# A change to a kernel

A Trainium2 kernel in raw Bass. Each change is traced through the code before it is run; then its result is given, and at the end why.

## The inputs

The reference program's inputs, by name, type and shape:

~~~text
L0_attn_emb: float32 [8, 256, 128]
L0_attn_W1: float32 [128, 128]
L0_attn_W2: float32 [128, 128]
L0_attn_W3: float32 [128, 128]
L0_attn_Wo: float32 [128, 128]
L0_ffn_Wqkv: float32 [6, 128, 3072]
L0_ffn_q_scale: float32 [6, 64]
L0_ffn_k_scale: float32 [6, 64]
L0_ffn_Wo: float32 [6, 1024, 128]
L0_ffn_ln_g: float32 [6, 128]
L0_ffn_ln_b: float32 [6, 128]
L0_ffn_W1: float32 [6, 128, 682]
L0_ffn_b1: float32 [6, 682]
L0_ffn_W2: float32 [6, 341, 128]
L0_ffn_b2: float32 [6, 128]
L0_c: float32 [8, 128]
L0_wmod: float32 [128, 768]
~~~

## The kernel

This version passes the check below. Parts that the changes do not touch are left out, as marked.

~~~python
from contextlib import ExitStack
import concourse.bass as bass
from concourse import mybir
ACT = mybir.ActivationFunctionType
ALU = mybir.AluOpType
AX = mybir.AxisListType
F32 = mybir.dt.float32
BF16 = mybir.dt.bfloat16
F32R = mybir.dt.float32r
P = 128
B, N, E = 8, 256, 128
T = B * N
DEPTH = 6
AH, AD = 8, 16
AG = E // AD
AW = 32
AT = N // AH
H, D = 16, 64
INNER = H * D
W = 32
SPAN = 96
U = N // P
HC = H // 2
VD = D + 1
ON = 66
OW = 96
HID = 341
HT = [(0, 128), (128, 128), (256, HID - 256)]
CH = 512
NC = T // CH
HP = N + 1
NEG = -1e30
CREDIT = 4
C_ID, C_MEAN, C_SUM2, C_MASK, C_ROPE, C_ROPE1 = 0, 128, 256, 384, 384 + 2 * SPAN, 384 + 2 * SPAN + 2 * 4 * D
C_END = C_ROPE1 + AG * AT
L_G, L_B, L_B2, L_BA, L_BG, L_END = 0, 1, 2, 3, 6, 9
def build(nc, xT, w1s, w2s, w3T, woT, cT, wmod, wqkv, scales, wo, params, w1, w2, consts, out):
    with ExitStack() as ctx:
        def sb(name, shape, dt=F32):
            return ctx.enter_context(nc.sbuf_tensor(name, shape, dt))
        def sem(name):
            return ctx.enter_context(nc.semaphore(name))
# ... lines 43 to 76 left out
        def take(at, *shape):
            n = 1
            for s in shape:
                n *= s
            assert at + n <= 15 * 1024
            v = arena[:, at:at + n]
            if len(shape) == 2:
                v = v.rearrange("p (a b) -> p a b", a=shape[0])
            elif len(shape) == 3:
                v = v.rearrange("p (a b c) -> p a b c", a=shape[0], b=shape[1])
            return v
# ... lines 88 to 122 left out
        ps = ctx.enter_context(nc.psum_tensor("ps", [P, 8, 512], F32))
        def pair_of_banks(g):
            return ps[:, 2 * g:2 * g + 2, :]
# ... lines 126 to 131 left out
        f_lower f_upper f_mean f_centred f_squared f_var f_log f_rstd f_normed f_scaled
        f_gate_up f_value_up f_gated f_prod f_down f_done
        w_high w_split rope_ready x_staged x_high x_split q_proj k_proj v_proj squared roped
        normed guarded logged inverted rope_added q_scaled k_scaled q_turned k_turned q_copied k_copied v_copied
# ... lines 136 to 139 left out
        def ln_tensor(pe, src, ready, k):
            for c in range(NC):
                ready(pe, c)
                pe.matmul(ps[:, c, :], mean_w, src[:, c, :], start=True, stop=True).then_inc(s["ln_mean"], 1)
            for c in range(NC):
                pe.wait_ge(s["ln_squared"], NC * k + c + 1)
                pe.matmul(ps[:, 4 + c, :], mean_w, ln_sq[:, c, :], start=True, stop=True).then_inc(s["ln_var"], 1)
        def ln_vector(dve, src, k):
            for c in range(NC):
                dve.wait_ge(s["ln_mean"], NC * k + c + 1)
                dve.tensor_tensor(ln_xc[:, c, :], src[:, c, :], ps[:, c, :], ALU.subtract)\
                   .then_inc(s["ln_centred"], 1)
            for c in range(NC):
                dve.wait_ge(s["ln_rstd"], NC * k + c + 1)
                dve.wait_ge(s["ln_centred"], NC * k + c + 1)
                dve.tensor_tensor(ln_xc[:, c, :], ln_xc[:, c, :], ln_r[:, c, :], ALU.mult)\
                   .then_inc(s["ln_normed"], 1)
        def ln_scalar(act, k):
            for c in range(NC):
                act.wait_ge(s["ln_centred"], NC * k + c + 1)
                act.activation(ln_sq[:, c, :], ln_xc[:, c, :], ACT.Square).then_inc(s["ln_squared"], 1)
            for c in range(NC):
                act.wait_ge(s["ln_var"], NC * k + c + 1)
                act.activation(ln_r[:, c, :], ps[:, 4 + c, :], ACT.Ln, bias=1e-5).then_inc(s["ln_log"], 1)
                act.wait_ge(s["ln_log"], NC * k + c + 1)
                act.activation(ln_r[:, c, :], ln_r[:, c, :], ACT.Exp, scale=-0.5).then_inc(s["ln_rstd"], 1)
        x1_c = x1[:, :].rearrange("p (c t) -> p c t", c=NC)
        credited = """
        f_lower f_upper f_mean f_centred f_squared f_var f_log f_rstd f_normed f_scaled
        f_gate_up f_value_up f_gated f_prod f_down f_done
        w_high w_split rope_ready x_staged x_high x_split q_proj k_proj v_proj squared roped
        normed guarded logged inverted rope_added q_scaled k_scaled q_turned k_turned q_copied k_copied v_copied
# ... lines 172 to 177 left out
        def snap(engine, value):
            return value if isinstance(value, int) else engine.snap(value)
        block = ctx.enter_context(nc.Block())
        @block.sync
        def _(sp):
# ... lines 183 to 190 left out
            with sp.Fori(0, DEPTH) as layer:
# ... lines 192 to 197 left out
                sp.dma_start(wo_sb[:, :, :], wo[layer, :, :].rearrange("(c p) e -> p c e", p=P))\
                  .then_inc(s["w_a_loaded"], 16)
                sp.wait_ge(s["f_done"], CREDIT + NC * layer)
                sp.dma_start(w1_sb[:, :], w1[layer, :, :]).then_inc(s["w_f_loaded"], 16)
                sp.dma_start(w2_sb[:, 0:2, :], w2[layer, 0:256, :].rearrange("(c p) e -> p c e", p=P))\
# ... lines 203 to 215 left out
            def rotate(pair, m):
                n = 2 * pair + m
                for j in range(2):
                    pool.wait_ge(s["roped"], CREDIT + 4 * n + 2 * j + 2)
                    pool.tensor_tensor(t_cos[:, j, :], t_cos[:, j, :], t_sin[:, j, :], ALU.add)\
                        .then_inc(s["rope_added"], 1)
                pool.wait_ge(s["inverted"], CREDIT + n + 1)
                pool.wait_ge(s["rope_added"], CREDIT + 2 * n + 2)
                k = t_cos[:, 1, :].rearrange("p (h d) -> p h d", h=H)
                pool.tensor_tensor(k, k, rnorm[:, H:2 * H].unsqueeze(2).to_broadcast([P, H, D]), ALU.mult)\
                    .then_inc(s["k_scaled"], 1)
            def tables(layer):
                pool.wait_ge(s["w_s_loaded"], 16 * layer + 16)
                pool.wait_ge(s["rope_added"], CREDIT + 32 * layer)
                for m in range(U):
                    pool.tensor_tensor(rope[:, m, :, :],
                                       cst[:, C_ROPE + 4 * D * m:C_ROPE + 4 * D * (m + 1)]
                                       .rearrange("p (k d) -> p k d", k=4), scl[:, :, :], ALU.mult)
                pool.drain().then_inc(s["rope_ready"], 1)
            def split_weights(layer):
                pool.wait_ge(s["w_high"], CREDIT + layer + 1)
                pool.tensor_tensor(wqkv_lo[:, :], wqkv_sb[:, :], wqkv_hi[:, :].bitcast(F32), ALU.subtract)\
                    .then_inc(s["w_split"], 1)
            def layer_body(layer, more):
                first = snap(pool, layer * B)
                with pool.Fori(0, B - 1) as b:
                    pair = pool.snap(first + b)
                    rotate(pair, 1)
                    rotate(pair + 1, 0)
                rotate(first + (B - 1), 1)
                if more:
                    split_weights(layer + 1)
                    tables(layer + 1)
                    rotate(first + B, 0)
# ... lines 250 to 256 left out
        def _(pe):
# ... lines 258 to 264 left out
            def x_ready(pe, c):
                pe.wait_ge(s["x_loaded"], 16)
# ... lines 267 to 280 left out
                                       a_h[:, CH * j:CH * j + CH], start=True, stop=True)
                    mm.then_inc(s["a_proj"], 1)
            for g in range(AG):
                pe.wait_ge(s["a_roped"], AG + g + 1)
                if g >= 2:
                    pe.wait_ge(s["a_k_ready"], g - 1)
                if g == 0:
                    pe.wait_ge(s["a_v_ready"], 16)
                pe.matmul(ps[:, 4 + g % 2, :], sum2_w, a_k[:, g, :], start=True, stop=True)\
                    .then_inc(s["a_summed"], 1)
            pe.wait_ge(s["a_k_ready"], AG)
            pe.wait_ge(s["a_roped"], 2 * AG)
            def a_scores(i, k, half):
                pe.wait_ge(s["a_staged"], 2 * i + 2)
                pe.wait_ge(s["a_exped"], CREDIT + 8 * i - 4 + 4 * half)
                for q in range(4):
                    j, c = 2 * half + q % 2, q // 2
                    mm = pe.matmul(ps[:, j, N * c:N * c + N], a_qs[32 * j:32 * j + 32, k, c, :],
                                   a_ks[32 * j:32 * j + 32, k, :], start=True, stop=True,
                                   tile_position=(32 * j, 0))
                mm.then_inc(s["a_scored"], 1)
            def a_turn(i, half):
                pe.wait_ge(s["a_exped"], CREDIT + 8 * i + 4 * half + 4)
                pe.wait_ge(s["a_pt_ready"], CREDIT + 2 * i + half)
                for q in range(4):
                    for kh in range(2):
                        mm = pe.transpose(ps[:, 4 + q // 2, P * (2 * (q % 2) + kh):][:, 0:P],
                                          a_p[:, 4 * half + q, P * kh:P * kh + P], ident)
                mm.then_inc(s["a_turned"], 1)
            def a_attend(i, k):
                pe.wait_ge(s["a_pt_ready"], CREDIT + 2 * i + 2)
                pe.wait_ge(s["a_v_staged"], i + 1)
                if not (isinstance(i, int) and i == 0):
                    pe.wait_ge(s["a_o_copied"], i)
                for c in range(2):
                    for kh in range(2):
                        for j in range(4):
                            mm = pe.matmul(ps[32 * j:32 * j + 32, 6, P * c:P * c + P], a_vs[:, k, j, kh, :],
                                           a_pt[:, 2 * j + c, kh, :], start=(kh == 0), stop=(kh == 1),
                                           tile_position=(0, 32 * j), skip_group_check=True)
                mm.then_inc(s["a_pv"], 1)
            def a_turn_o(i):
                pe.wait_ge(s["a_o_copied"], i + 1)
                pe.wait_ge(s["a_o_ready"], CREDIT + i)
                for c in range(2):
                    mm = pe.transpose(ps[:, 7, P * c:P * c + P], a_of[:, c, :], ident)
                mm.then_inc(s["a_o_turned"], 1)
            def a_step(i, k, before=True, more=True):
                a_turn(i, 0)
                if more:
                    a_scores(i + 1, 1 - k, 0)
                a_turn(i, 1)
                if more:
                    a_scores(i + 1, 1 - k, 1)
                if before:
                    a_turn_o(i - 1)
                a_attend(i, k)
            a_scores(0, 0, 0)
            a_scores(0, 0, 1)
            a_step(0, 0, before=False)
            a_step(1, 1)
            with pe.Fori(1, AH - 1) as two:
                a_step(pe.snap(2 * two), 0)
                a_step(pe.snap(2 * two + 1), 1)
            a_step(2 * AH - 2, 0)
            a_step(2 * AH - 1, 1, more=False)
            a_turn_o(2 * AH - 1)
            pe.wait_ge(s["a_o_ready"], CREDIT + 2 * AH)
            for b in range(B):
                for c in range(2):
                    mm = pe.matmul(ps[:, b // 2, N * (b % 2) + P * c:][:, 0:P],
                                   a_o[:, b // 2, c, b % 2, :, :].rearrange("p h d -> p (h d)"), a_wo,
                                   start=True, stop=True)
                if b % 2:
                    mm.then_inc(s["a_out_mm"], 1)
            def x1_chunk(pe, c):
                pe.wait_ge(s["x1_ready"], 2 * c + 2)
            ln_tensor(pe, x1_c, x1_chunk, 1)
            def q_k(pair, m):
                n = 2 * pair + m
                pe.wait_ge(s["x_split"], CREDIT + n + 1)
                for j, done in ((0, "q_proj"), (1, "k_proj")):
                    if j == 0:
                        pe.wait_ge(s["q_copied"], CREDIT + n)
                    else:
                        pe.wait_ge(s["k_copied"], CREDIT + 5 * pair + 3 * m)
                    project_in(m, j, 2 * j).then_inc(s[done], 1)
            def project_in(m, j, bank):
                for c in range(2):
                    w = slice(INNER * j + 512 * c, INNER * j + 512 * c + 512)
                    pe.matmul(ps[:, bank + c, :], x_lo[:, m, :], wqkv_hi[:, w], start=True, stop=False)
                for c in range(2):
                    w = slice(INNER * j + 512 * c, INNER * j + 512 * c + 512)
                    pe.matmul(ps[:, bank + c, :], x_hi[:, m, :], wqkv_lo[:, w], start=False, stop=False)
                    mm = pe.matmul(ps[:, bank + c, :], x_hi[:, m, :], wqkv_hi[:, w], start=False, stop=True)
                return mm
            def v(pair, m):
                n = 2 * pair + m
                pe.wait_ge(s["roped"], CREDIT + 4 * n + 2)
                pe.wait_ge(s["squared"], CREDIT + 2 * n + 2)
                project_in(m, 2, 0).then_inc(s["v_proj"], 1)
            def turn_q_k(pair, m, before=False):
                n = 2 * pair + m
                for j, ready, done in ((0, "q_scaled", "q_turned"), (1, "k_scaled", "k_turned")):
                    pe.wait_ge(s[ready], CREDIT + n + 1)
                    if j == 0:
                        pe.wait_ge(s["v_copied"], CREDIT + 7 * pair + 3 + 4 * m)
                    else:
                        pe.wait_ge(s["roped"], CREDIT + 4 * n + 4)
                        pe.wait_ge(s["squared"], CREDIT + 2 * n + 1)
                        if before:
                            pe.wait_ge(s["att_done"], CREDIT + n - 1)
                    for c in range(H // 2):
                        mm = pe.transpose(ps[:, 2 * j + c // 4, P * (c % 4):][:, 0:P],
                                          t_cos[:, j, P * c:P * c + P], ident)
                    mm.then_inc(s[done], 1)
            def scores(pair, m, groups=(0, 1)):
                n = 2 * pair + m
                pe.wait_ge(s["q_copied"], CREDIT + n + 1)
                pe.wait_ge(s["k_copied"], CREDIT + 5 * pair + 3 + 2 * m)
                for g in groups:
                    pe.wait_ge(s["o_copied" if g == 0 else "o_normed"], CREDIT + n * (1 + g))
                    for c in range(2):
                        pe.matmul(ps[:, 4 + 2 * g + c, 0:4 * SPAN], ident_bf[:, :],
                                  mask_bf[:, m, :, :].rearrange("p a b -> p (a b)"),
                                  start=True, stop=False, skip_group_check=True)
                        for hh in range(4):
                            h = HC * g + 2 * hh + c
                            r = D * c
                            for j in range(2):
                                mm = pe.matmul(ps[64 * j:64 * j + 64, 4 + 2 * g + c, SPAN * hh:SPAN * hh + SPAN],
                                               q_t[r:r + D, h // 2, 64 * j:64 * j + 64],
                                               k_t[r:r + D, m, h // 2, j, :],
                                               start=False, stop=(hh == 3), skip_group_check=True,
                                               tile_position=(r, 64 * j))
                    mm.then_inc(s["scored"], 1)
            def turn_p(pair, m):
                n = 2 * pair + m
                for g in range(2):
                    pe.wait_ge(s["exped"], CREDIT + 2 * n + g + 1)
                    pe.wait_ge(s["centred"], CREDIT + 2 * n + g + 1)
                    for hh in range(HC):
                        mm = pe.transpose(ps[0:SPAN, 4 + 2 * g + hh // 4, P * (hh % 4):][:, 0:P],
                                          s_sb[:, g, hh, :], ident)
                    mm.then_inc(s["p_turned"], 1)
            def attend(pair, m):
                n = 2 * pair + m
                pe.wait_ge(s["v_copied"], CREDIT + 7 * pair + 3 + 4 * m)
                for g in range(2):
                    pe.wait_ge(s["p_copied"], CREDIT + 2 * n + g + 1)
                    for hh in range(HC):
                        h = HC * g + hh
                        for j in range(2):
                            mm = pe.matmul(ps[64 * j:64 * j + 64, 4 + 2 * g + hh // 4, OW * (hh % 4):][:, 0:ON],
                                           p_t[0:SPAN, h, 64 * j:64 * j + 64],
                                           v_sb[0:SPAN, m, j, VD * h:VD * h + ON], start=True,
                                           stop=True, skip_group_check=True, tile_position=(0, 64 * j))
                    mm.then_inc(s["attended"], 1)
            def project(pair, m):
                n = 2 * pair + m
                pe.wait_ge(s["o_normed"], CREDIT + 2 * n + 2)
                for c in range(H // 2):
                    mm = pe.transpose(ps[:, 4 + c // 4, P * (c % 4):][:, 0:P], o_n[:, P * c:P * c + P], ident)
                mm.then_inc(s["o_turned"], 1)
            def project_out(n, bank, under=None):
                pe.wait_ge(s["o_copied"], CREDIT + n + 1)
                if bank == 2 and under:
                    pe.wait_ge(s["roped"], CREDIT + 4 * n + 12)
                    pe.wait_ge(s["squared"], CREDIT + 2 * n + 6)
                for c in range(H // 2):
                    mm = pe.matmul(ps[:, bank, 0:P], wo_sb[:, c, :], o_t[:, c, :], start=(c == 0),
                                   stop=(c == H // 2 - 1))
                mm.then_inc(s["projected"], 1)
            def step(pair, m, after, before=True):
                q_k(*after)
                scores(pair, m, (0,))
                v(*after)
                scores(pair, m, (1,))
                if before:
                    project_out(2 * pair + m - 1, 2, True)
                turn_p(pair, m)
                attend(pair, m)
                turn_q_k(*after, before=before)
                project(pair, m)
            def mean(layer, c):
                q = NC * layer + c
                pe.wait_ge(s["f_lower"], CREDIT + q + 1)
                pe.wait_ge(s["f_upper"], CREDIT + q + 1)
                pe.wait_ge(s["f_centred"], CREDIT + q - 1)
                pe.matmul(ps[:, c % 2, :], mean_w, f_x[:, c % 2, :], start=True, stop=True)\
                  .then_inc(s["f_mean"], 1)
            def variance(layer, c):
                q = NC * layer + c
                pe.wait_ge(s["f_squared"], CREDIT + q + 1)
                pe.wait_ge(s["f_log"], CREDIT + q - 1)
                pe.matmul(ps[:, 2 + c % 2, :], mean_w, f_sq[:, c % 2, :], start=True, stop=True)\
                  .then_inc(s["f_var"], 1)
            def last_step(layer, pair):
                scores(pair, 1)
                project_out(2 * pair, 2)
                mean(layer, 0)
                mean(layer, 1)
                turn_p(pair, 1)
                pe.wait_ge(s["att_done"], CREDIT + 2 * pair + 1)
                variance(layer, 0)
                variance(layer, 1)
                attend(pair, 1)
                mean(layer, 2)
                project(pair, 1)
                project_out(2 * pair + 1, 6)
                variance(layer, 2)
            def feed_forward(layer, more):
                first = NC * layer
                def gate_up(c, i):
                    at, size = HT[i]
                    k = 3 * c + i
                    pe.wait_ge(s["f_gated"], CREDIT + 3 * first + k - 1)
                    pe.matmul(ps[0:size, 4 + k % 2, :], w1_sb[:, HID + at:HID + at + size], f_xn[:, c, :],
                              start=True, stop=True).then_inc(s["f_gate_up"], 1)
                def value_up(c, i):
                    at, size = HT[i]
                    pe.wait_ge(s["f_prod"], CREDIT + 3 * first + 3 * c + i)
                    pe.matmul(ps[0:size, 6, :], w1_sb[:, at:at + size], f_xn[:, c, :],
                              start=True, stop=True).then_inc(s["f_value_up"], 1)
                def down(c, i):
                    at, size = HT[i]
                    pe.wait_ge(s["f_prod"], CREDIT + 3 * first + 3 * c + i + 1)
                    if i == 0:
                        pe.wait_ge(s["f_done"], CREDIT + first + c)
                    mm = pe.matmul(ps[:, 7, :], w2_sb[0:size, i, :], f_a[0:size, i, :],
                                   start=(i == 0), stop=(i == 2))
                    if i == 2:
                        mm.then_inc(s["f_down"], 1)
                pe.wait_ge(s["w_f_loaded"], 64 * layer + 64)
                for c in range(NC):
                    if c == 3 and more:
                        pe.wait_ge(s["w_split"], CREDIT + layer + 2)
                        pe.wait_ge(s["w_a_loaded"], 16 * layer + 32)
                        pe.wait_ge(s["f_centred"], CREDIT + first + NC)
                        pe.wait_ge(s["f_log"], CREDIT + first + NC)
                        q_k(layer * B + B, 0)
                    pe.wait_ge(s["f_scaled"], CREDIT + first + c + 1)
                    gate_up(c, 0)
                    gate_up(c, 1)
                    if c:
                        down(c - 1, 2)
                    else:
                        pe.wait_ge(s["att_done"], CREDIT + 16 * layer + 16)
                    value_up(c, 0)
                    if c == 3 and more:
                        v(layer * B + B, 0)
                    gate_up(c, 2)
                    value_up(c, 1)
                    down(c, 0)
                    value_up(c, 2)
                    down(c, 1)
                    if c == 0:
                        mean(layer, 3)
                    if c == 1:
                        variance(layer, 3)
                down(NC - 1, 2)
                if more:
                    turn_q_k(layer * B + B, 0)
            def layer_body(layer, more):
                first = snap(pe, layer * B)
                step(first, 0, (first, 1), before=False)
                step(first, 1, (first + 1, 0))
                with pe.Fori(1, B - 1) as b:
                    pair = pe.snap(first + b)
                    step(pair, 0, (pair, 1))
                    step(pair, 1, (pair + 1, 0))
                last = snap(pe, first + (B - 1))
                step(last, 0, (last, 1))
                last_step(layer, last)
                feed_forward(layer, more)
            pe.wait_ge(s["zeroed"], 3)
            pe.wait_ge(s["bf_ready"], 2)
            pe.wait_ge(s["w_split"], CREDIT + 1)
            pe.wait_ge(s["w_a_loaded"], 16)
            q_k(0, 0)
            v(0, 0)
            turn_q_k(0, 0)
            with pe.Fori(0, DEPTH - 1) as layer:
                layer_body(layer, True)
            layer_body(DEPTH - 1, False)
        @block.scalar
        def _(act):
            act.preload_act_table_set("natural_log_exp_and_others")
            act.wait_ge(s["mod_loaded"], 32)
            act.activation(a_sil, a_cT, ACT.Exp, scale=-1.0).then_inc(s["silu_e"], 1)
            act.wait_ge(s["mod_mm"], 1)
            act.activation(mod[:, :, :].rearrange("p k b -> p (k b)"), ps[:, 7, 0:6 * B], ACT.Copy)\
               .then_inc(s["mod_ready"], 1)
            ln_scalar(act, 0)
            def round_weights(layer):
                act.wait_ge(s["w_q_loaded"], 16 * layer + 16)
                act.wait_ge(s["v_proj"], CREDIT + 16 * layer)
                act.activation(wqkv_hi[:, :], wqkv_sb[:, :], ACT.Copy).then_inc(s["w_high"], 1)
            round_weights(0)
            act.wait_ge(s["a_v_mm"], 1)
            act.wait_ge(s["a_zeroed"], 1)
            for a in range(4):
                for r in range(4):
                    act.activation(a_v[32 * r:32 * r + 32, :, :, :, 0:AD]
                                   .rearrange("p j (u a) k d -> p (j u) a k d", a=4)[:, :, a, :, :],
                                   ps[32 * a:32 * a + 32, 4:8, :]
                                   .rearrange("p b (u k r d) -> p (b u) k r d", u=4, k=2, r=4)[:, :, :, r, :],
                                   ACT.Copy).then_inc(s["a_v_ready"], 1)
            for g in range(AG):
                act.wait_ge(s["a_summed"], g + 1)
                act.activation(a_k[:, g, :], ps[:, 4 + g % 2, :], ACT.Copy).then_inc(s["a_k_ready"], 1)
            def a_exps(i, half):
                act.wait_ge(s["a_negated"], 2 * i + half + 1)
                act.wait_ge(s["a_turned"], CREDIT + 2 * i - 1 + half)
                for q in range(4):
                    k = 4 * half + q
                    act.activation(a_p[:, k, :], ps[:, 2 * half + q // 2, N * (q % 2):][:, 0:N], ACT.Exp,
                                   bias=a_nmax[:, k:k + 1], scale=AH ** -0.5).then_inc(s["a_exped"], 1)
            def a_copy_p(i, half):
                act.wait_ge(s["a_turned"], CREDIT + 2 * i + half + 1)
                act.wait_ge(s["a_pv"], CREDIT + i)
                act.activation(a_pt[:, 4 * half:4 * half + 4, :, :].rearrange("p a b c -> p (a b c)"),
                               ps[:, 4:6, :].rearrange("p a b -> p (a b)"), ACT.Copy)\
                   .then_inc(s["a_pt_ready"], 1)
            def a_stage_v(i, k):
                act.wait_ge(s["a_pv"], CREDIT + i - 1)
                act.activation(a_vs[:, k, :, :, :].rearrange("p j k d -> p j (k d)"),
                               a_v[:, :, bass.ds(i, 1), :, :].rearrange("p j i k d -> p j (i k d)"), ACT.Copy)\
                   .then_inc(s["a_v_staged"], 1)
            def a_step(i, k, more=True):
                a_exps(i, 0)
                a_exps(i, 1)
                a_copy_p(i, 0)
                if more:
                    a_stage_v(i + 1, 1 - k)
                a_copy_p(i, 1)
            act.wait_ge(s["a_v_ready"], 16)
            a_stage_v(0, 0)
            a_step(0, 0)
            a_step(1, 1)
            with act.Fori(1, AH - 1) as two:
                a_step(act.snap(2 * two), 0)
                a_step(act.snap(2 * two + 1), 1)
            a_step(2 * AH - 2, 0)
            a_step(2 * AH - 1, 1, more=False)
            ln_scalar(act, 1)
            def squares(pair, m):
                n = 2 * pair + m
                act.wait_ge(s["k_proj"], CREDIT + n + 1)
                act.wait_ge(s["normed"], CREDIT + 2 * n)
                act.activation(sq[:, 1, :], pair_of_banks(1).rearrange("p a b -> p (a b)"),
                               ACT.Square).then_inc(s["squared"], 1)
                act.wait_ge(s["roped"], CREDIT + 4 * n + 2)
                act.activation(sq[:, 0, :], pair_of_banks(0).rearrange("p a b -> p (a b)"),
                               ACT.Square).then_inc(s["squared"], 1)
            def inverse_norms(pair, m):
                n = 2 * pair + m
                act.wait_ge(s["guarded"], CREDIT + n + 1)
                act.activation(norml[:, :], norm2[:, :], ACT.Ln, scale=2.0 ** 24).then_inc(s["logged"], 1)
                act.wait_ge(s["logged"], CREDIT + n + 1)
                act.wait_ge(s["q_scaled"], CREDIT + n)
                act.wait_ge(s["k_scaled"], CREDIT + n)
                act.activation(rnorm[:, :], norml[:, :], ACT.Exp, scale=-0.5, bias=8.317766166719343)\
                   .then_inc(s["inverted"], 1)
            def copy_q_k(pair, m):
                n = 2 * pair + m
                act.wait_ge(s["q_turned"], CREDIT + n + 1)
                act.wait_ge(s["scored"], CREDIT + 2 * n)
                act.activation(q_t.rearrange("p a b -> p (a b)"),
                               pair_of_banks(0).rearrange("p a b -> p (a b)"), ACT.Copy)\
                   .then_inc(s["q_copied"], 1)
                act.wait_ge(s["k_turned"], CREDIT + n + 1)
                src = pair_of_banks(1).rearrange("p a (b c) -> p (a b) c", b=4)
                act.activation(k_t[:, m, :, :, 0:64], src.rearrange("p b (j k) -> p b j k", j=2), ACT.Copy)\
                   .then_inc(s["k_copied"], 1)
                act.activation(k_t[:, m, :, 1, 64:SPAN], src[:, :, 32:64], ACT.Copy).then_inc(s["k_copied"], 1)
                if m == 0:
                    act.activation(k_t[:, 1, :, 0, 64:SPAN], src[:, :, P - W:P], ACT.Copy)\
                       .then_inc(s["k_copied"], 1)
            def copy_v(pair, m, parts):
                if 0 in parts:
                    act.wait_ge(s["v_proj"], CREDIT + 2 * pair + m + 1)
                    act.wait_ge(s["attended"], CREDIT + 4 * pair - 2 * (1 - m))
                for k in parts:
                    half, there, here, rows = ((0, 0, 0, 64), (1, 0, 64, 64), (1, 64, 32, 32))[k]
                    act.activation(v_sb[there:there + rows, m, half, 0:H * VD]
                                   .rearrange("p (h d) -> p h d", h=H)[:, :, 0:D],
                                   pair_of_banks(0)[here:here + rows].rearrange("p a (b c) -> p (a b) c", b=8),
                                   ACT.Copy).then_inc(s["v_copied"], 1)
            def copy_v_before(pair):
                act.wait_ge(s["attended"], CREDIT + 4 * pair)
                act.wait_ge(s["v_copied"], CREDIT + 7 * pair + 3)
                act.activation(v_sb[64:96, 1, 0, 0:H * VD].rearrange("p (h d) -> p h d", h=H)[:, :, 0:D],
                               v_sb[32:64, 0, 1, 0:H * VD].rearrange("p (h d) -> p h d", h=H)[:, :, 0:D],
                               ACT.Copy).then_inc(s["v_copied"], 1)
            def exps(pair, m, g):
                n = 2 * pair + m
                act.wait_ge(s["centred"], CREDIT + 2 * n + g + 1)
                v = s_sb[:, g, :, :].rearrange("p h k -> p (h k)")
                act.activation(v, v, ACT.Exp).then_inc(s["exped"], 1)
            def copy_p(pair, m, g):
                n = 2 * pair + m
                act.wait_ge(s["p_turned"], CREDIT + 2 * n + g + 1)
                act.wait_ge(s["attended"], CREDIT + 2 * n)
                act.activation(p_t[0:SPAN, HC * g:HC * g + HC, :].rearrange("p a b -> p (a b)"),
                               pair_of_banks(2 + g)[0:SPAN].rearrange("p a b -> p (a b)"), ACT.Copy)\
                   .then_inc(s["p_copied"], 1)
            def copy_o(pair, m):
                n = 2 * pair + m
                act.wait_ge(s["o_turned"], CREDIT + n + 1)
                act.wait_ge(s["projected"], CREDIT + n)
                act.activation(o_t.rearrange("p a b -> p (a b)"),
                               pair_of_banks(2).rearrange("p a b -> p (a b)"), ACT.Copy)\
                   .then_inc(s["o_copied"], 1)
            def step(pair, m, after):
                squares(*after)
                copy_v(*after, (0, 1))
                exps(pair, m, 0)
                exps(pair, m, 1)
                copy_p(pair, m, 0)
                copy_p(pair, m, 1)
                inverse_norms(*after)
                copy_v(*after, (2,))
                copy_q_k(*after)
                copy_o(pair, m)
                if m == 1:
                    copy_v_before(pair + 1)
            def shift(layer, c):
                act.wait_ge(s["att_done"], CREDIT + 16 * layer + 4 * c + 4)
                act.wait_ge(s["f_centred"], CREDIT + NC * layer + c - 1)
                act.activation(f_x[64:128, c % 2, :].rearrange("p (b t) -> p b t", b=2),
                               h1_b[64:128, 2 * c:2 * c + 2, 0:N], ACT.Copy).then_inc(s["f_upper"], 1)
            def square(layer, c):
                q = NC * layer + c
                act.wait_ge(s["f_centred"], CREDIT + q + 1)
                act.wait_ge(s["f_normed"], CREDIT + q - 1)
                act.activation(f_sq[:, c % 2, :], f_xn[:, c, :], ACT.Square).then_inc(s["f_squared"], 1)
            def inverse_deviation(layer, c):
                q = NC * layer + c
                act.wait_ge(s["f_var"], CREDIT + q + 1)
                act.activation(f_sq[:, c % 2, :], ps[:, 2 + c % 2, :], ACT.Ln, bias=1e-5).then_inc(s["f_log"], 1)
                act.wait_ge(s["f_log"], CREDIT + q + 1)
                act.activation(f_sq[:, c % 2, :], f_sq[:, c % 2, :], ACT.Exp, scale=-0.5)\
                   .then_inc(s["f_rstd"], 1)
            def last_step(layer, pair, more):
                shift(layer, 0)
                shift(layer, 1)
                exps(pair, 1, 0)
                exps(pair, 1, 1)
                if more:
                    round_weights(layer + 1)
                square(layer, 0)
                square(layer, 1)
                copy_p(pair, 1, 0)
                copy_p(pair, 1, 1)
                shift(layer, 2)
                inverse_deviation(layer, 0)
                inverse_deviation(layer, 1)
                copy_o(pair, 1)
                square(layer, 2)
                inverse_deviation(layer, 2)
                shift(layer, 3)
            def gates(layer, c, tiles=(0, 1, 2)):
                for i in tiles:
                    size = HT[i][1]
                    k = 3 * c + i
                    act.wait_ge(s["f_gate_up"], CREDIT + 3 * NC * layer + k + 1)
                    act.wait_ge(s["f_prod"], CREDIT + 3 * NC * layer + k - 2)
                    act.activation(f_g[0:size, i, :], ps[0:size, 4 + k % 2, :], ACT.Gelu,
                                   bias=par[0:size, L_BG + i:L_BG + i + 1]).then_inc(s["f_gated"], 1)
            def feed_forward(layer, more):
                act.wait_ge(s["attended"], CREDIT + 32 * layer + 32)
                gates(layer, 0)
                square(layer, 3)
                gates(layer, 1)
                act.preload_act_table_set("natural_log_exp_and_others")
                inverse_deviation(layer, 3)
                gates(layer, 2)
                if more:
                    squares(layer * B + B, 0)
                gates(layer, 3, (0, 1))
                if more:
                    copy_v(layer * B + B, 0, (0, 1))
                gates(layer, 3, (2,))
                if more:
                    copy_v(layer * B + B, 0, (2,))
                    act.preload_act_table_set("natural_log_exp_and_others")
                    inverse_norms(layer * B + B, 0)
                    copy_q_k(layer * B + B, 0)
                    copy_v_before(layer * B + B)
            def layer_body(layer, more):
                first = snap(act, layer * B)
                with act.Fori(0, B - 1) as b:
                    pair = act.snap(first + b)
                    step(pair, 0, (pair, 1))
                    step(pair, 1, (pair + 1, 0))
                last = snap(act, first + (B - 1))
                step(last, 0, (last, 1))
                last_step(layer, last, more)
                feed_forward(layer, more)
            act.wait_ge(s["zeroed"], 3)
            act.preload_act_table_set("natural_log_exp_and_others")
            squares(0, 0)
            copy_v(0, 0, (0, 1))
            inverse_norms(0, 0)
            copy_v(0, 0, (2,))
            copy_q_k(0, 0)
            copy_v_before(0)
            with act.Fori(0, DEPTH - 1) as layer:
                act.preload_act_table_set("natural_log_exp_and_others")
                layer_body(layer, True)
            act.preload_act_table_set("natural_log_exp_and_others")
            layer_body(DEPTH - 1, False)
        @block.vector
        def _(dve):
            for name in credited:
                dve.sem_inc(s[name], CREDIT)
            dve.wait_ge(s["silu_e"], 1)
            dve.tensor_scalar(a_sil, a_sil, 1.0, None, ALU.add).then_inc(s["silu_1"], 1)
            dve.wait_ge(s["silu_1"], 1)
            dve.reciprocal(a_sil, a_sil).then_inc(s["silu_r"], 1)
            dve.wait_ge(s["silu_r"], 1)
            dve.tensor_tensor(a_sil, a_sil, a_cT, ALU.mult).then_inc(s["silu_ready"], 1)
            dve.wait_ge(s["const_loaded"], 16)
            dve.tensor_copy(ident_bf[:, :], ident).then_inc(s["bf_ready"], 1)
            dve.tensor_copy(mask_bf[:, :, :, :],
                            cst[:, C_MASK:C_MASK + U * SPAN].rearrange("p (m k) -> p m k", m=U)
                            .unsqueeze(2).to_broadcast([P, U, 4, SPAN])).then_inc(s["bf_ready"], 1)
            dve.wait_ge(s["mod_ready"], 1)
            for n, k in enumerate((2, 5)):
                dve.tensor_scalar(gate[:, n, :], mod[:, k, :], 0.25, None, ALU.max).then_inc(s["gate_abs"], 1)
                dve.wait_ge(s["gate_abs"], 2 * n + 1)
                dve.scalar_tensor_tensor(gate[:, n, :], mod[:, k, :], -1.0, gate[:, n, :], ALU.mult, ALU.max)\
                   .then_inc(s["gate_abs"], 1)
                dve.tensor_scalar(mod[:, k, :], mod[:, k, :], 0.0, 2.0, ALU.is_ge, ALU.mult)\
                   .then_inc(s["gate_sign"], 1)
            dve.wait_ge(s["gate_sign"], 2)
            dve.wait_ge(s["gate_abs"], 4)
            for n, k in enumerate((2, 5)):
                dve.scalar_tensor_tensor(gate[:, n, :], mod[:, k, :], -1.0, gate[:, n, :], ALU.add, ALU.mult)\
                   .then_inc(s["gate_sign"], 1)
            for k in (1, 4):
                dve.tensor_scalar(mod[:, k, :], mod[:, k, :], 1.0, None, ALU.add).then_inc(s["gate_sign"], 1)
            dve.wait_ge(s["gate_sign"], 6)
            dve.wait_ge(s["x_loaded"], 16)
            ln_vector(dve, x1_c, 0)
            xc = ln_xc.rearrange("p c t -> p (c t)")
            for b in range(B):
                dve.wait_ge(s["ln_normed"], b // 2 + 1)
                dve.tensor_scalar(a_h[:, N * b:N * b + N], xc[:, N * b:N * b + N], mod[:, 1, b:b + 1],
                                  mod[:, 0, b:b + 1], ALU.mult, ALU.add).then_inc(s["ln_scaled"], 1)
            dve.wait_ge(s["ln_scaled"], B)
            tab = cst[:, C_ROPE1:C_ROPE1 + AG * AT].rearrange("p (g t) -> p g t", g=AG)
            for n, dst in enumerate((a_q, a_k)):
                for g in range(AG):
                    i = n * AG + g
                    dve.wait_ge(s["a_proj"], i + 1)
                    dve.tensor_tensor(dst[:, g, :].rearrange("p (i t) -> p i t", t=AT),
                                      ps[:, i % 4, :].rearrange("p (i t) -> p i t", t=AT),
                                      tab[:, g, :].unsqueeze(1).to_broadcast([P, CH // AT, AT]), ALU.mult)\
                       .then_inc(s["a_roped"], 1)
            def a_stage(i, k):
                if not isinstance(i, int) or i >= 2:
                    dve.wait_ge(s["a_scored"], CREDIT + 2 * i - 2)
                dve.tensor_copy(a_qs[:, k, :, :].rearrange("p c (g t) -> p c g t", g=AG),
                                a_q[:, :, bass.ds(AT * i, AT)].rearrange("p g (c t) -> p c g t", c=2))\
                   .then_inc(s["a_staged"], 1)
                dve.tensor_copy(a_ks[:, k, :].rearrange("p (g t) -> p g t", g=AG),
                                a_k[:, :, bass.ds(AT * i, AT)]).then_inc(s["a_staged"], 1)
            def a_maximum(i, half):
                dve.wait_ge(s["a_scored"], CREDIT + 2 * i + half + 1)
                mx = a_max[:, 4 * half:4 * half + 4]
                dve.tensor_reduce(mx, ps[:, 2 * half:2 * half + 2, :].rearrange("p a (b c) -> p (a b) c", b=2),
                                  AX.X, ALU.max).then_inc(s["a_maxed"], 1)
                dve.wait_ge(s["a_maxed"], 2 * i + half + 1)
                dve.wait_ge(s["a_exped"], CREDIT + 8 * i - 4 + 4 * half)
                dve.tensor_scalar(a_nmax[:, 4 * half:4 * half + 4], mx, -AH ** -0.5, None, ALU.mult)\
                   .then_inc(s["a_negated"], 1)
            def a_copy_o(i):
                dve.wait_ge(s["a_pv"], CREDIT + i + 1)
                dve.tensor_copy(a_of[:, :, :], ps[:, 6, 0:2 * P].rearrange("p (c q) -> p c q", c=2))\
                   .then_inc(s["a_o_copied"], 1)
            def a_normalise(i):
                dve.wait_ge(s["a_o_turned"], i + 1)
                o = ps[:, 7, 0:2 * P].rearrange("p (c j d) -> p c j d", c=2, j=4)
                dve.reciprocal(a_rden[:, :, :], o[:, :, :, AD]).then_inc(s["a_recip"], 1)
                dve.wait_ge(s["a_recip"], i + 1)
                dve.tensor_tensor(a_o_i[:, :, :, bass.ds(i, 1), :].rearrange("p j c i d -> p c j (i d)"),
                                  o[:, :, :, 0:AD], a_rden[:, :, :].unsqueeze(3).to_broadcast([P, 2, 4, AD]),
                                  ALU.mult).then_inc(s["a_o_ready"], 1)
            def a_step(i, k, before=True, more=True, stage=True):
                if more:
                    a_maximum(i + 1, 0)
                    a_maximum(i + 1, 1)
                if before:
                    a_normalise(i - 1)
                if stage:
                    a_stage(i + 2, k)
                a_copy_o(i)
# ... lines 880 to 901 left out
            def modulate(b):
                dve.wait_ge(s["ln_normed"], NC + b // 2 + 1)
                dve.tensor_scalar(h0[:, HP * b + 1:HP * b + HP], xc[:, N * b:N * b + N], mod[:, 4, b:b + 1],
                                  mod[:, 3, b:b + 1], ALU.mult, ALU.add).then_inc(s["h0_ready"], 1)
# ... lines 906 to 918 left out
            def norms(pair, m):
                n = 2 * pair + m
                for j in (1, 0):
                    dve.wait_ge(s["squared"], CREDIT + 2 * n + 2 - j)
                    dve.wait_ge(s["logged"], CREDIT + n)
                    dve.tensor_reduce(norm2[:, H * j:H * j + H], sq[:, j, :].rearrange("p (h d) -> p h d", h=H),
                                      AX.X, ALU.add).then_inc(s["normed"], 1)
                dve.wait_ge(s["normed"], CREDIT + 2 * n + 2)
                dve.tensor_scalar(norm2[:, :], norm2[:, :], 1e-24, None, ALU.max).then_inc(s["guarded"], 1)
            def centre(pair, m, g):
                n = 2 * pair + m
                dve.wait_ge(s["scored"], CREDIT + 2 * n + g + 1)
                src = pair_of_banks(2 + g)[:, :, 0:4 * SPAN].rearrange("p a (h k) -> p a h k", h=4)
                mx = rmax[:, HC * g:HC * g + HC].rearrange("p (h a) -> p a h", a=2)
                dve.tensor_reduce(mx, src, AX.X, ALU.max)\
                   .then_inc(s["maxed"], 1)
                dve.wait_ge(s["maxed"], CREDIT + 2 * n + g + 1)
                dve.wait_ge(s["p_turned"], CREDIT + 2 * n)
                dve.tensor_tensor(s_sb[:, g, :, :].rearrange("p (h a) k -> p a h k", a=2), src,
                                  mx.unsqueeze(3).to_broadcast([P, 2, 4, SPAN]), ALU.subtract).then_inc(s["centred"], 1)
            def normalise(pair, m, g):
                n = 2 * pair + m
                dve.wait_ge(s["attended"], CREDIT + 2 * n + g + 1)
                o = pair_of_banks(2 + g)[:, :, 0:4 * OW].rearrange("p a (h k) -> p a h k", h=4)
                rd = rden[:, HC * g:HC * g + HC].rearrange("p (a h) -> p a h", a=2)
                dve.reciprocal(rd, o[:, :, :, D]).then_inc(s["recip"], 1)
                dve.wait_ge(s["recip"], CREDIT + 2 * n + g + 1)
                dve.wait_ge(s["o_turned"], CREDIT + n)
                dve.tensor_tensor(o_n[:, HC * D * g:HC * D * (g + 1)]
                                  .rearrange("p (a h d) -> p a h d", a=2, h=4), o[:, :, :, 0:D],
                                  rd.unsqueeze(3).to_broadcast([P, 2, 4, D]), ALU.mult)\
                   .then_inc(s["o_normed"], 1)
            def residual(n, b, m, bank=2):
                col = b * HP + (1 + P * m)
                dve.wait_ge(s["projected"], CREDIT + n + 1)
                dve.tensor_tensor(h1[:, bass.ds(col, P)], ps[:, bank, 0:P], h0[:, bass.ds(col, P)], ALU.add)\
                   .then_inc(s["att_done"], 1)
            def stage(b, n, m):
                col = b * HP + P * m
                dve.tensor_scalar(x_u[0:64, m, :], h0[0:64, bass.ds(col + 1, P)], 1.0, None, ALU.mult)\
                   .then_inc(s["x_staged"], 1)
                dve.tensor_scalar(x_u[64:128, m, :], h0[64:128, bass.ds(col, P)], 1.0, None, ALU.mult)\
                   .then_inc(s["x_staged"], 1)
                dve.wait_ge(s["x_staged"], CREDIT + 2 * n + 2)
                dve.tensor_copy(x_hi[:, m, :], x_u[:, m, :]).then_inc(s["x_high"], 1)
                dve.wait_ge(s["x_high"], CREDIT + n + 1)
                dve.tensor_tensor(x_lo[:, m, :], x_u[:, m, :], x_hi[:, m, :].bitcast(F32), ALU.subtract)\
                   .then_inc(s["x_split"], 1)
            def scale_q(pair, m):
                n = 2 * pair + m
                dve.wait_ge(s["inverted"], CREDIT + n + 1)
                dve.wait_ge(s["rope_added"], CREDIT + 2 * n + 1)
                q = t_cos[:, 0, :].rearrange("p (h d) -> p h d", h=H)
                dve.tensor_tensor(q, q, rnorm[:, 0:H].unsqueeze(2).to_broadcast([P, H, D]), ALU.mult)\
                   .then_inc(s["q_scaled"], 1)
            def step(pair, b, m, after, before=True, ahead=True):
                rope_products(*after)
                centre(pair, m, 0)
                centre(pair, m, 1)
                if before:
                    residual(2 * pair + m - 1, b if m else b - 1, 1 - m)
                norms(*after)
                scale_q(*after)
                normalise(pair, m, 0)
                normalise(pair, m, 1)
                if ahead:
                    dve.wait_ge(s["v_proj"], CREDIT + 2 * pair + m + 1)
                    stage(b + 1, 2 * pair + m + 2, m)
            def shift(layer, c):
                q = NC * layer + c
                dve.wait_ge(s["att_done"], CREDIT + 16 * layer + 4 * c + 4)
                dve.wait_ge(s["f_centred"], CREDIT + q - 1)
                dve.tensor_copy(f_x[0:64, c % 2, :].rearrange("p (b t) -> p b t", b=2),
                                h1_b[0:64, 2 * c:2 * c + 2, 1:HP]).then_inc(s["f_lower"], 1)
            def subtract_mean(layer, c):
                dve.wait_ge(s["f_mean"], CREDIT + NC * layer + c + 1)
                dve.tensor_tensor(f_xn[:, c, :], f_x[:, c % 2, :], ps[:, c % 2, :], ALU.subtract)\
                   .then_inc(s["f_centred"], 1)
            def divide(layer, c):
                q = NC * layer + c
                dve.wait_ge(s["f_rstd"], CREDIT + q + 1)
                dve.wait_ge(s["f_centred"], CREDIT + q + 1)
                dve.tensor_tensor(f_xn[:, c, :], f_xn[:, c, :], f_sq[:, c % 2, :], ALU.mult)\
                   .then_inc(s["f_normed"], 1)
                dve.wait_ge(s["f_normed"], CREDIT + q + 1)
                dve.tensor_scalar(f_xn[:, c, :], f_xn[:, c, :], par[:, L_G:L_G + 1], par[:, L_B:L_B + 1],
                                  ALU.mult, ALU.add).then_inc(s["f_scaled"], 1)
# ... lines 1006 to 1023 left out
            def feed_forward(layer, more):
                first = NC * layer
                def product(c, i):
                    size = HT[i][1]
                    k = 3 * first + 3 * c + i
                    dve.wait_ge(s["f_gated"], CREDIT + k + 1)
                    dve.wait_ge(s["f_value_up"], CREDIT + k + 1)
                    dve.wait_ge(s["f_down"], CREDIT + first + c)
                    dve.scalar_tensor_tensor(f_a[0:size, i, :], ps[0:size, 6, :],
                                             par[0:size, L_BA + i:L_BA + i + 1], f_g[0:size, i, :],
                                             ALU.add, ALU.mult).then_inc(s["f_prod"], 1)
                def add(c):
                    dve.wait_ge(s["f_down"], CREDIT + first + c + 1)
                    dve.scalar_tensor_tensor(h0_b[:, 2 * c:2 * c + 2, 1:HP],
                                             ps[:, 7, :].rearrange("p (b t) -> p b t", b=2), par[:, L_B2:L_B2 + 1],
                                             h1_b[:, 2 * c:2 * c + 2, 1:HP], ALU.add, ALU.add)\
                       .then_inc(s["f_done"], 1)
                dve.wait_ge(s["attended"], CREDIT + 32 * layer + 32)
                for c in range(NC):
                    for i in range(3):
                        product(c, i)
                        if c == 1 and i < 2 and more:
                            if i == 0:
                                dve.wait_ge(s["f_done"], CREDIT + first + 1)
                                dve.wait_ge(s["v_proj"], CREDIT + 16 * layer + 16)
                            stage(0, 16 * layer + 16 + i, i)
# ... lines 1050 to 1061 left out
                    if not more:
                        dve.wait_ge(s["f_done"], CREDIT + first + c + 1)
                        for b in (2 * c, 2 * c + 1):
                            dve.scalar_tensor_tensor(x1[:, N * b:N * b + N], h0[:, HP * b + 1:HP * b + HP],
                                                     gate[:, 1, b:b + 1], x1[:, N * b:N * b + N],
                                                     ALU.mult, ALU.add).then_inc(s["final_done"], 1)
            def layer_body(layer, more):
                first = snap(dve, layer * B)
                step(first, 0, 0, (first, 1), before=False)
                step(first, 0, 1, (first + 1, 0))
                with dve.Fori(1, B - 1) as b:
                    pair = dve.snap(first + b)
                    step(pair, b, 0, (pair, 1))
                    step(pair, b, 1, (pair + 1, 0))
                last = snap(dve, first + (B - 1))
                step(last, B - 1, 0, (last, 1), ahead=False)
                last_step(layer, last)
                feed_forward(layer, more)
# ... lines 1080 to 1096 left out
def constants():
# ... lines 1098 to 1125 left out
    both = np.concatenate([np.cos(fr), np.sin(fr) * sign], -1).reshape(AT, AG, 2 * AD)
    c[:, C_ROPE1:] = np.tile(both.transpose(2, 1, 0).reshape(2 * AD, AG * AT), (4, 1))
    return c
def kernel(**inputs):
# ... lines 1130 to 1134 left out
    def stacked(w):
        w = w.reshape(AG, AD // 2, 2, E)
        return np.stack([w, w[:, :, ::-1]], 1).reshape(AG * 2 * AD, E).T
    def tiles(b):
        return np.pad(b, ((0, 0), (0, 3 * P - HID))).reshape(DEPTH, 3, P).transpose(0, 2, 1)
# ... lines 1140 to 1160 left out
    args = [nc.dram_tensor(n, a.shape, mybir.dt.from_np(a.dtype), kind="ExternalInput").ap()
            for n, a in arrays.items()]
    out = nc.dram_tensor("out", (E, T), F32, kind="ExternalOutput").ap()
# ... lines 1164 to 1167 left out
~~~

## The check

Each version is built for the chip and then run in the instruction-level simulator with its race detector on. The run must end, and the outputs must be finite and agree with the reference within bounds. A version can fail by a data race, a semaphore race, a deadlock, NaN or inf, wrong values, a read of memory that it has not written, or a refusal by the build. The simulator fills memory that was never written with NaN and refuses most reads of bytes that still belong to an earlier tile.

## Change 1, to the kernel above

~~~diff
--- before.py
+++ after.py
@@ -453,9 +453,8 @@
                 mm.then_inc(s["projected"], 1)
             def step(pair, m, after, before=True):
                 q_k(*after)
-                scores(pair, m, (0,))
+                scores(pair, m)
                 v(*after)
-                scores(pair, m, (1,))
                 if before:
                     project_out(2 * pair + m - 1, 2, True)
                 turn_p(pair, m)
@@ -694,13 +693,13 @@
                    .then_inc(s["o_copied"], 1)
             def step(pair, m, after):
                 squares(*after)
-                copy_v(*after, (0, 1))
                 exps(pair, m, 0)
+                copy_v(*after, (0,))
                 exps(pair, m, 1)
                 copy_p(pair, m, 0)
                 copy_p(pair, m, 1)
                 inverse_norms(*after)
-                copy_v(*after, (2,))
+                copy_v(*after, (1, 2))
                 copy_q_k(*after)
                 copy_o(pair, m)
                 if m == 1:
~~~

### Trace

1. Hunks.
 - Tensor engine `step`: `scores(pair, m, (0,))` and `(1,)` merge into `scores(pair, m)` ahead of `v(*after)`. This touches banks 4-7, `scored`, `o_copied`, `o_normed`, and `v` in banks 0-1 with `v_proj`.
 - Scalar `step`: `copy_v(*after, (0, 1))` becomes part 0 placed after `exps(pair, m, 0)`, while part 1 joins part 2 after `inverse_norms`. This touches `v_sb`, banks 0-1 and `v_copied`.

2. Group 1 now writes banks 6-7 before `v`. Is bank 6-7 free? It waits `o_normed >= CREDIT + n * (1 + g)`. For n=0 that is CREDIT. For n=5 it is CREDIT+10, both `normalise` groups of step 4. The previous `project` had already waited `CREDIT + 2 * n + 2` with n=4, the same value, so the new position adds no fresh dependency. Group 0 keeps `o_copied >= CREDIT + n`. Operands `q_t` and `k_t` are covered by the waits at the head of `scores`, which group 0 already passed.

3. Could adjacent groups collide in one bank across row tiles? Bank `4 + 2 * g + c` goes with row `r = D * c`, so row 0 uses banks 4 and 6, and row 64 uses banks 5 and 7. Each bank's score products keep a single row position; the full-row mask product precedes them. The Trainium skill's PSUM page warns about different row tiles in one bank; the move does not bring such a pair closer. `last_step` issues the groups back to back too, and `v` follows in banks 0-1, away from bank 7.

4. Is `q_t` overwritten too soon? `copy_q_k(*after)` waits `scored >= CREDIT + 2 * n'`, n'=n+1, hence CREDIT+2n+2: both groups of the current step. Each group still increments once, in order.

5. Can the later `v` starve anybody? `v` needs `roped` at CREDIT+4n'+2 and `squared` at CREDIT+2n'+2. `squares(*after)` is first on the scalar queue and `rope_products(*after)` first on the vector queue; neither printed call needs the current scores. The inside of `rope_products` is left out. Vector then runs `centre` 0 and 1, whose scores no longer stand behind `v`. `residual` waits for `projected`, issued after `v`, and `v` does not wait for it.

6. Scalar order, n=0, after=(0,1): `squares`, `exps` 0 (needs `centred` CREDIT+1), `copy_v` part 0 (needs `v_proj` CREDIT+2 and `attended` CREDIT+0), `exps` 1, `copy_p` 0 and 1. The tensor queue has `v` before `turn_p`, and `turn_p` needs `exped`. Part 0 therefore waits only for a `v` that comes earlier. `attend(0,0)` needs `v_copied >= CREDIT+3`, supplied by the prologue. No cycle. Middle n=7 (pair 3, m=1), after=(4,0): `attended >= CREDIT+14`, which is step 6's pair of attends, already issued. Last full call, after=(last,1), waits `attended >= CREDIT+4*last`, from the previous step.

7. Part 1 is now called without 0 in `parts`, so it skips the `v_proj` and `attended` waits. Does that expose it? Part 0 precedes it on the same scalar queue with both waits, and both values only grow. The destination `v_sb[0:64, m, 1]` was last read by the attend covered there.

8. Do banks 0-1 stay intact until the later part 1 read? The next writer is `turn_q_k` j=0, which waits `v_copied >= CREDIT + 7 * pair + 3 + 4 * m` for `after`. For (0,1): the prologue gives 3 plus 1 from `copy_v_before`, then three parts make 7. The target 7 includes part 2, last in either ordering. `project_out` uses bank 2. `q_k` next needs `q_copied`. No vector line printed reads banks 0-1 in this interval: `normalise` and `centre` use 4-7 and `residual` bank 2.

9. Does part 1's lateness reach another reader? `copy_v_before(pair + 1)` reads `v_sb[32:64, 0, 1]`, and waits `v_copied >= CREDIT + 7 * (pair+1) + 3`, all three parts of (pair+1, 0). The target of `attend` is likewise the full count. Part 1 overwriting what an earlier `copy_v_before` read is ordered by part 0's `v_proj` wait: the tensor engine issues that `v` only after `turn_q_k` has waited for the full `v_copied` count of the pair before, which includes its `copy_v_before`.

10. Could `turn_q_k` holding for part 1 stall scalar? Parts 1 and 2 follow `inverse_norms`, which needs `guarded` from `norms`. That needs `squared` and, through `residual`, the already issued `project_out`. Part 2 stood there before, so the hold is of the same form. Counts in `feed_forward` and the prologue are unaffected.

11. Riskiest access: the delayed part 1 read of banks 0-1, closed by the full `v_copied` wait in `turn_q_k`. No fault was found; the forecast is a pass, with the hidden `rope_products` body as the residual doubt.

Verdict before the run: it passes the check (chance of passing: 94 in 100).

### Result

The version failed with a data race.

~~~text
PsumBankConflict: PSUM bank conflict (core 0): PE WRITE(ps) and the earlier DVE READ(ps) both use PSUM bank 7, partitions 0-31, and nothing orders them: the earlier instruction is DVE instruction #600 and engine PE is only synchronized with DVE instructions through #599.
Prior Instruction I-5613 : DVE TensorScalarPtr wait:S[f_down]>=R[DVE_tmp_5479] out=[dt.float32@h0_set+1543:[[2056, 128], [257, 2], [1, 256]]] in=[dt.float32@ps_set+3584:[[4096, 128], [1, 512]], dt.float32@par_set+2:[[9, 128], [1, 1]], dt.float32@h1_set+1543:[[2056, 128], [257, 2], [1, 256]]] op0=AluOpType.add reverse0=False op1=AluOpType.add reverse1=False apply_transpose=False is_tensor_scalar_addr=False is_scalar_tensor_tensor=True is_tensor_tensor_scan=False negate_second_output=False  update:S[f_done]++1
Current Instruction I-1023 :  PE Matmult out=[dt.float32@ps_set+3584:[[4096, 128], [1, 384]]] in=[dt.bfloat16@mask_bf_set:[[768, 128], [1, 384]], dt.bfloat16@ident_bf_set:[[128, 128], [1, 128]]] start_tensor_calc=True stop_tensor_calc=False tile_size=(128, 128) tile_position=(0, 0) 
~~~

## Trying a fix

The message pairs DVE #600, which adds `ps_set+3584` to `h1_set+1543` (1543 = 6*257+1), with mask matmul I-1023 into bank 7. The read is `add(3)` of `feed_forward`; the write is group 1, c=1 of a layer's first `step`. Step 2 checked bank 7 only against `normalise`. At n=16*layer, `o_normed >= CREDIT + 2*n` counts attention's last normalisation, before `add(3)`. `down(3, 0)` waited `f_done` only to `CREDIT + first + 3`, hence `add(2)`. Formerly `v(first, 1)` stood between: its `roped` wait likely counts vector work of the next `step`, queued after `add(3)`. Merging the groups ahead of `v` removed that order. PE needs `f_done >= CREDIT + NC*layer` before group 1. The head of PE `layer_body` has `layer` at hand and keeps both groups together. Banks 4-6 are already closed by `f_prod` through `down(3, 2)`; other printed steps have their bank 7 reader in `normalise`.

~~~diff
--- before.py
+++ after.py
@@ -543,4 +543,5 @@
             def layer_body(layer, more):
                 first = snap(pe, layer * B)
+                pe.wait_ge(s["f_done"], CREDIT + NC * layer)
                 step(first, 0, (first, 1), before=False)
                 step(first, 1, (first + 1, 0))
~~~

Each layer adds NC counts to `f_done`, so the new wait covers all four `add` reads of the preceding layer, and layer 0 passes on CREDIT. `add(3)` needs `f_down` from `down(NC - 1, 2)`, already issued, so no cycle shows in printed code. The residual risk is a left-out vector line that puts work needing the next PE step before `add(3)`, or another order that `v` used to supply. Neither looks likely. Chance of passing: 92 in 100.

The patched version passed the check.

The run confirms the missing order at the layer change; the patched version was not run on a chip. The wait cures the fault, since it covers the fourth `add`. It also holds `q_k(first, 1)` and group 0, which do not touch bank 7, so their overlap with that `add` is given up. The end of `feed_forward`, after `turn_q_k`, would serve too. What `roped` formerly ordered stays a guess at the left-out `rope_products`.

## Why change 1 failed

A TensorE write to a PSUM bank must be ordered, by a wait of its own or through earlier waits, after the bank's last reader in the phase before, not only after its last reader within attention. The Trainium skill's PSUM page says that a TensorE write and a VectorE read in one bank and quadrant at once raise `PSUM_COLLISION`, and that the read mostly gets wrong data. The missing order is real on a chip; whether the two would overlap was not run.

The trace in hindsight. Step 2 went wrong. It tested `o_normed` at n=0 and n=5 and concluded that the new position "adds no fresh dependency". As proof that banks 6-7 are free, that holds only between steps of one layer. It was never tried at n=16, where the last users of those banks belong to `feed_forward`. The printed `ps[:, 7, :]` in `add`, beside `down`'s `f_done` wait of `CREDIT + first + c`, would have shown the gap.

Step 5 examined the moved `v` only for starvation. It quoted the `roped` and `squared` waits without asking what they had protected for the group 1 scores that used to follow. Step 10's remark that counts in `feed_forward` are unaffected is true but leaves the bank handover unexamined. Step 11 therefore ranked the wrong access as riskiest. The findings of steps 6, 8 and 9 on `copy_v` hold.

To carry over. When PSUM writes move ahead of a block that waits, list what that block's waits also ordered, and test the first trip of each later layer against the last reader of the bank in the preceding phase.
